# A change to a kernel

A Trainium2 kernel in raw Bass. Each change is traced through the code before it is run; then its result is given, and at the end why.

## The inputs

The reference program's inputs, by name, type and shape:

~~~text
x: float32 [2, 1024, 256]
ctx_1024: float32 [2, 77, 256]
mask_BxS2_bf0: bool [2, 77]
g_xattn: float32 [1]
g_ffn: float32 [1]
L0_xattn_wq: float32 [256, 256]
L0_xattn_bq: float32 [256]
L0_xattn_wk: float32 [256, 256]
L0_xattn_bk: float32 [256]
L0_xattn_wv: float32 [256, 256]
L0_xattn_bv: float32 [256]
L0_xattn_wo: float32 [256, 256]
L0_xattn_bo: float32 [256]
L0_ffn_Wr: float32 [256, 8]
L0_ffn_br: float32 [8]
L0_ffn_ln_g: float32 [256]
L0_ffn_ln_b: float32 [256]
L0_ffn_W1: float32 [8, 256, 1024]
L0_ffn_b1: float32 [8, 1024]
L0_ffn_W2: float32 [8, 1024, 256]
L0_ffn_b2: float32 [8, 256]
~~~

## The kernel

This version passes the check below. Parts that the changes do not touch are left out, as marked.

~~~python
from contextlib import ExitStack
import concourse.bass as bass
from concourse import mybir
F32 = mybir.dt.float32
BF16 = mybir.dt.bfloat16
I32 = mybir.dt.int32
U8 = mybir.dt.uint8
ALU = mybir.AluOpType
ACT = mybir.ActivationFunctionType
AX = mybir.AxisListType
B, S, D = 2, 1024, 256
H, DH = 16, 16
LK = 77
E, F = 8, 1024
T = B * S
NT = T // 128
TPB = NT // B
NS = NT + E - 1
NC = 10
HK = H * LK
PW = 520
NEG = -1.0e30
EPS = 1e-5
ROUND = 1.5 * 2.0 ** 30
CONST_COLS = [
    ("ident", 128), ("bdm", 8), ("causal", LK),
    ("w8", 8), ("w8m", 8), ("k128", 24), ("tri8", 64), ("iota23", NS), ("iota128", 128),
    ("pcol", 1), ("t1", NT), ("mhalf", 1),
]
CONST_AT = {}
_at = 0
for _n, _w in CONST_COLS:
    CONST_AT[_n] = (_at, _at + _w)
    _at += _w
CONST_W = _at
def chunk_head(c):
    return min((128 * c) // LK, H - 3)
class Queues:
    def __init__(self, sems):
        self.sems = sems
        self.items = {k: [] for k in sems}
        self.count = {k: 0 for k in sems}
        self.level = 0
    def put(self, eng, fn, *waits, inc=True):
        self.items[eng].append((fn, [w for w in waits if w is not None], inc, self.level))
        if inc:
            self.count[eng] += 1
        return (self.sems[eng], self.count[eng])
    def emit(self, name, eng, goes_on=None, otherwise=None):
        passed = {}
        arms = []
        for fn, waits, inc, level in self.items[name]:
            while len(arms) < level:
                arms.append(eng.If(goes_on(len(arms) + 1)))
                arms[-1].__enter__()
            need = {}
            for sem, v in waits:
                if passed.get(id(sem), 0) < v and need.get(id(sem), (None, 0))[1] < v:
                    need[id(sem)] = (sem, v)
# ... lines 60 to 71 left out
def flamingo(nc, x, ctx_in, mask, g_x, g_f, wq, bq, wk, bk, wv, bv, wo, bo,
             Wr, br, ln_g, ln_b, W1, b1, W2, b2, consts, sel, out):
    scratch = nc.dram_tensor("rows_dram", [T, PW], F32, kind="Internal").ap()
    x_rows = x.rearrange("b s d -> (b s) d")
    out_rows = out.rearrange("b s d -> (b s) d")
    with ExitStack() as ctx:
        def sb(name, shape, dt=F32):
            return ctx.enter_context(nc.sbuf_tensor(name, shape, dt))
        def sem(name):
            return ctx.enter_context(nc.semaphore(name))
        W1s = sb("W1s", [128, E * 2048])
        W2s = sb("W2s", [128, E * 2048])
        cst = sb("cst", [128, CONST_W])
        xs = sb("xs", [128, NT, D])
        wT = {n: sb(f"{n}T", [128, 2, D]) for n in ("wq", "wo")}
        bcol = sb("bcol", [128, 8])
        bob = sb("bob", [128, D])
        brb = sb("brb", [128, E])
        wrs = sb("wrs", [128, 2, E])
        gx = sb("gx", [128, 2])
        tg = sb("tg", [128, 2])
        maskr = sb("maskr", [128, B * LK], U8)
        valid = sb("valid", [128, B, LK])
        vm = sb("vm", [128, 18])
        pois = sb("pois", [128, 2 * B])
        cz = sb("cz", [128, 2 * B])
        vcol = sb("vcol", [128, B])
        Kbd = sb("Kbd", [128, B, 2, 8 * LK])
        VB = sb("VB", [128, B, NC, 51])
        bias0 = sb("bias0", [128, B, LK], BF16)
        identb = sb("identb", [128, 128], BF16)
        upperb = sb("upperb", [128, 128], BF16)
        iotab = sb("iotab", [128, 128], BF16)
        onesb = sb("onesb", [128, 128], BF16)
        st = sb("st", [128, 4, 8])
        mv1 = sb("mv1", [128, 4, 4])
        mv2 = sb("mv2", [128, 4, 8])
        XX = sb("XX", [128, 2, 4, 128])
        QT = sb("QT", [128, 2, 128])
        mx = sb("mx", [128, 2, H])
        Pb = sb("Pb", [128, 2, NC * 128])
        PT = sb("PT", [128, 2, NC, 128])
        rden = sb("rden", [128, 2, H])
        On = sb("On", [128, D])
        OT = sb("OT", [128, 2, 128])
        xl = sb("xl", [128, 2, D])
        xh = sb("xh", [128, 2, D])
        pay = sb("pay", [128, 3, PW])
        Lg = sb("Lg", [128, 2, 4, E])
        oh = sb("oh", [128, NT, E], BF16)
        idxg = sb("idxg", [128, NS], I32)
        idxs = sb("idxs", [128, NS], I32)
        slot_e = sb("slot_e", [128, NS + 1], I32)
        at = {"W1": [W1s, 6 * 2048], "W2": [W2s, 6 * 2048]}
        def stage(w, n, parts=128):
            buf, lo = at[w]
            at[w][1] = lo + n
            return buf[0:parts, lo:lo + n]
        wr4 = {n: stage("W1", 512).rearrange("p (k d) -> p k d", k=2) for n in ("wk", "wq", "wv", "wo")}
        for n in ("wk", "wv"):
            wT[n] = stage("W1", 512).rearrange("p (k d) -> p k d", k=2)
        bvb = stage("W1", D)
        vtmp = stage("W1", D, LK)
        scr = stage("W1", 320)
        selv = stage("W2", NC * 128, LK)
        bmask = stage("W2", NC * 51)
        ctxs = stage("W2", 512, LK).rearrange("p (b d) -> p b d", b=B)
        ctxT = stage("W2", 2 * B * LK).rearrange("p (k n) -> p k n", k=2)
        KT = stage("W2", 2 * B * LK).rearrange("p (m b k) -> p m b k", m=2, b=B)
        KV = stage("W2", 2 * B * LK).rearrange("p (m b k) -> p m b k", m=2, b=B)
        vnat = stage("W2", B * H * 17, LK).rearrange("p (b h w) -> p b h w", b=B, w=17)
        brow = stage("W2", 128, 8)
        KI = stage("W2", B * LK).rearrange("p (b k) -> p b k", b=B)
        upper = stage("W1", 128)
        kflat = Kbd[:, :, :, :].rearrange("p b m n -> p (b m n)")
        zin = [kflat[:, PW * n:PW * n + PW] for n in range(3)] + [pay[:, n, :] for n in range(3)]
        NZ = len(zin)
        yo = kflat[:, 3 * PW:3 * PW + 2 * D].rearrange("p (n w) -> p n w", n=2)
        b1c = kflat[:, 2100:2100 + 8 * NS].rearrange("p (c s) -> p c s", c=8)
        b1s = xs[0:E, 0:4, :].rearrange("p t d -> p (t d)")
        b2s = xs[0:E, 4, :]
        znT = XX[:, :, 0:2, :]
        dsp = xh[:, :, :].rearrange("p n d -> p (n d)")
        hA = Pb[:, :, 0:F]
        hT = PT[:, :, 0:8, :]
        def cv(name):
            a, b_ = CONST_AT[name]
            return cst[:, a:b_]
        ident = cv("ident")
        pS = ctx.enter_context(nc.psum_tensor("pS", [128, 4, 512], F32))
        pT = ctx.enter_context(nc.psum_tensor("pT", [128, 2, 512], F32))
        pA = ctx.enter_context(nc.psum_tensor("pA", [128, 512], F32))
        pB = ctx.enter_context(nc.psum_tensor("pB", [128, 512], F32))
        q = Queues({n: sem(f"s_{n}") for n in ("pe", "act", "dve", "pool", "sp")})
        put = q.put
        dsem = {}
        def load(eng, key, dst, src, *waits):
            s = dsem[key] = sem(f"d_{key}")
            put(eng, lambda e: e.dma_start(dst, src).then_inc(s, 16), *waits, inc=False)
            return (s, 16)
        def mm(o, l, r, *waits, start=True, stop=True, inc=True, skip=False):
            return put("pe", lambda e: e.matmul(o, l, r, start=start, stop=stop, skip_group_check=skip),
                       *waits, inc=inc)
        def tr(o, i, *waits, inc=True, idn=None):
            n = i.shape[0]
            idn = ident if idn is None else idn
            return put("pe", lambda e: e.transpose(o, i, idn[0:n, 0:n]), *waits, inc=inc)
        def cp(eng, o, i, *waits):
            if eng == "act":
                return put("act", lambda e: e.activation(o, i, ACT.Copy), *waits)
            return put(eng, lambda e: e.tensor_copy(o, i), *waits)
        def act(o, i, f, *waits, **kw):
            return put("act", lambda e: e.activation(o, i, f, **kw), *waits)
        def ts(eng, o, i, s1, s2, o0, o1, *waits):
            if o1 is None:
                return put(eng, lambda e: e.tensor_scalar(o, i, s1, None, o0), *waits)
            return put(eng, lambda e: e.tensor_scalar(o, i, s1, s2, o0, o1), *waits)
        def tt(eng, o, a, b_, op, *waits):
            return put(eng, lambda e: e.tensor_tensor(o, a, b_, op), *waits)
        def stt(o, a, s, b_, o0, o1, *waits):
            return put("dve", lambda e: e.scalar_tensor_tensor(out=o, in0=a, scalar=s, in1=b_, op0=o0, op1=o1),
                       *waits)
        def red(o, i, op, *waits):
            return put("dve", lambda e: e.tensor_reduce(o, i, AX.X, op), *waits)
        w_nat = {"wq": wq, "wk": wk, "wv": wv, "wo": wo}
        def load_w(eng, n):
            return load(eng, n, wr4[n], w_nat[n].rearrange("(k p) d -> p k d", p=128))
        def load_x(c):
            return load("sp", f"x{c}", xs[:, 4 * c:4 * c + 4, :],
                        x_rows[512 * c:512 * c + 512, :].rearrange("(t p) d -> p t d", p=128))
# ... lines 202 to 208 left out
        bqc, bkc, lgc, lbc = (bcol[:, 2 * j:2 * j + 2] for j in range(4))
# ... lines 210 to 221 left out
        d_wr = load("sp", "wr", wrs[:, :, :], Wr.rearrange("(k p) e -> p k e", p=128))
# ... lines 223 to 225 left out
        d_W1, d_W2 = [], []
        def load_expert(e_, *waits):
            d_W1.append(load("sp", f"W1_{e_}", W1s[:, 2048 * e_:2048 * e_ + 2048].rearrange("p (k f) -> p k f", k=2),
                             W1[e_].rearrange("(k p) f -> p k f", p=128), *waits))
            d_W2.append(load("sp", f"W2_{e_}", W2s[:, 2048 * e_:2048 * e_ + 2048].rearrange("p (k f) -> p k f", k=8),
                             W2[e_].rearrange("(k p) f -> p k f", p=128), *waits))
        for e_ in range(6):
            load_expert(e_)
# ... lines 234 to 242 left out
        free = {"A": None, "B": None, "S0": None, "S1": None, "T0": None, "T1": None}
        bank = {"A": pA, "B": pB, "S0": pS[:, 0, :], "S1": pS[:, 2, :], "T0": pT[:, 0, :], "T1": pT[:, 1, :]}
        def w_transposed(n, bk_, eng):
            for k in range(2):
                for m in range(2):
# ... lines 248 to 270 left out
        t_bcol = cp("dve", bcol[:, :], pB[:, 0:8], t)
# ... lines 272 to 289 left out
        def keys(b, m, eng):
            u = stt(KT[:, m, b, :], KI[:, b, :], kmean[:, 2 * m + b:2 * m + b + 1], KV[:, m, b, :], ALU.mult, ALU.add,
                    t_mean, t_inv)
            t_kbd[b, m] = tt(eng, Kbd[:, b, m, :].rearrange("p (j k) -> p j k", j=8),
                             KT[:, m, b, :].unsqueeze(1).broadcast_to([128, 8, LK]),
                             cv("bdm").unsqueeze(2).broadcast_to([128, 8, LK]), ALU.mult, u, d_cst)
        t_bias0 = {}
        def mask_bias(b):
            t = ts("dve", scr[:, 80:157], valid[:, b, :], -1.0, 1.0, ALU.mult, ALU.add, t_v, t_bias0.get(b - 1))
            t = tt("dve", scr[:, 160:160 + LK], scr[:, 80:157], cv("causal"), ALU.max, t, d_cst)
            t_bias0[b] = ts("dve", bias0[:, b, :], scr[:, 160:160 + LK], oma, None, ALU.mult, None, t, t_oma)
        def values():
            w_transposed("wv", "T1", "act")
            for b in range(B):
                for k in range(2):
                    t = mm(pB[0:LK, 256 * b:256 * b + 256], ctxT[:, k, LK * b:LK * b + LK], wT["wv"][:, k, :],
                           t_wT["wv"], t_ctxT, free["B"], start=(k == 0), stop=(k == 1), inc=(b == 1 and k == 1))
            t1 = None
            for b in range(B):
                u = tt("dve", vtmp, pB[0:LK, 256 * b:256 * b + 256], bvb[0:LK, :], ALU.add, t, d_bv, t1)
                free["B"] = u
                t1 = ts("dve", vnat[:, b, :, 0:16], vtmp.rearrange("p (h d) -> p h d", h=H),
                        vcol[0:LK, b:b + 1], None, ALU.mult, None, u, t_vc)
                t2 = cp("dve", vnat[:, b, :, 16:17], vcol[0:LK, b:b + 1].unsqueeze(1).broadcast_to([LK, H, 1]), t_vc)
            w_transposed("wo", "T0", "dve")
            for g in range(2):
                for c in range(5 * g, 5 * g + 5):
                    h0 = chunk_head(c)
                    t = mm(bank[f"T{g}"][:, 102 * (c - 5 * g):102 * (c - 5 * g) + 102].rearrange("p (b w) -> p b w", b=B),
                           selv[:, 128 * c:128 * c + 128], vnat[:, :, h0:h0 + 3, :].rearrange("p b h w -> p b (h w)"),
                           t2, d_sel, free[f"T{g}"], inc=(c == 5 * g + 4))
                u = tt("dve", VB[:, :, 5 * g:5 * g + 5, :],
                       bank[f"T{g}"][:, 0:510].rearrange("p (c b w) -> p b c w", c=5, b=B),
                       bmask.rearrange("p (c w) -> p c w", c=NC)[:, 5 * g:5 * g + 5, :].unsqueeze(1).broadcast_to(
                           [128, B, 5, 51]), ALU.mult, t, d_bm)
                free[f"T{g}"] = u
            return u
# ... lines 327 to 336 left out
        tok = {}
        mhalf = cv("mhalf")
        rsem = [sem(f"d_row{n}") for n in range(3)]
        def ln1(i):
            j = i % 4
            t = put("dve", lambda e: e.bn_stats(st[:, j, 0:6], xs[:, i, :]), d_x[i // 4])
            t = put("dve", lambda e: e.bn_aggr(mv1[:, j, 0:2], st[:, j, 0:6]), t)
            t = ts("pool", mv1[:, j, 2:3], mv1[:, j, 1:2], EPS, None, ALU.add, None, t)
            tok["r1", i] = tt("pool", mv1[:, j, 3:4], mv1[:, j, 2:3], mhalf, ALU.pow, t, d_cst)
        def ln1b_xh(i):
            j = i % 4
            tok["xh", i] = ts("dve", xh[:, i % 2, :], xs[:, i, :], mv1[:, j, 0:1], mv1[:, j, 3:4], ALU.subtract,
                              ALU.mult, tok["r1", i], tok.get(("xT_pe", i - 2)))
        def ln1b_xb(i):
            tok["xb", i] = tt("pool", xs[:, i, :], xs[:, i, :], bob[:, :], ALU.add, tok["xh", i], t_bo)
        def xx_pe(i, j):
            parts = [(0, i, "xT_pe", xh, ("xh", i))] if i < NT else []
            parts += [(2, j, "xlT_pe", xl, ("xl", j))] if j >= 0 else []
            for at, n, key, src, made in parts:
                for k in range(2):
                    t = tr(pA[:, 128 * (at + k):128 * (at + k) + 128], src[:, n % 2, 128 * k:128 * k + 128], tok[made],
                           free["A"], inc=(k == 1))
                tok[key, n] = t
            lo, hi = 128 * parts[0][0], 128 * parts[-1][0] + 256
            u = cp("act", XX[:, i % 2, :, :].rearrange("p k n -> p (k n)")[:, lo:hi], pA[:, lo:hi], t,
                   tok.get(("Q_pe", i - 2)), tok.get(("lg_pe", j - 2)))
            tok["xT", i] = tok["xlT", j] = free["A"] = u
        def q_pe(i):
            for m in range(2):
                o = (pA, bank["T0"])[m][:, 0:128]
                for k in range(2):
                    t = mm(o, wT["wq"][:, k, 128 * m:128 * m + 128], XX[:, i % 2, k, :], tok["xT", i],
                           free["AT"[m] + "0"[0:m]], t_wT["wq"], start=(k == 0), stop=(k == 1), inc=(k == 1))
                tok["Q", i, m] = free["AT"[m] + "0"[0:m]] = act(
                    QT[:, m, :], o, ACT.Identity, t, t_bcol, tok.get(("S_pe", i - 1, m)), bias=bqc[:, m:m + 1])
            tok["Q_pe", i] = t
        def s_pe(i, m):
            b, first = i // TPB, i % TPB == 0
            for n in range(2):
                o = pS[:, 2 * m + n, 0:308]
                t = mm(o, QT[:, m, :], Kbd[:, b, m, 308 * n:308 * n + 308], tok["Q", i, m], free[f"S{m}"], t_kbd[b, m],
                       stop=not first, inc=(n == 1 and not first))
                if first:
                    t = mm(o.rearrange("p (h k) -> p h k", h=4), identb[:, :],
                           bias0[:, b, :].unsqueeze(1).broadcast_to([128, 4, LK]), t_idb, t_bias0[b], start=False,
                           inc=(n == 1))
            tok["S_pe", i, m] = t
# ... lines 384 to 392 left out
        def sexp(i, m):
            p2 = Pb[:, i % 2, 616 * m:616 * m + 616]
            tok["P", i, m] = act(p2, p2, ACT.Exp, tok["Sm", i, m], scale=0.25)
# ... lines 396 to 412 left out
        def pv_pe(i):
            b = i // TPB
            for c in range(NC):
                n = min(128, HK - 128 * c)
                h0 = chunk_head(c)
                t = mm(pB[:, 17 * h0:17 * h0 + 51], PT[0:n, i % 2, c, :], VB[0:n, b, c, :], tok["PT", i, c // 4],
                       free["B"], t_vb, start=(c == 0), stop=(c == NC - 1), inc=(c == NC - 1), skip=True)
            tok["PV_pe", i] = t
        def norm(i):
            t = tok["PV_pe", i]
            o3 = pB[:, 0:272].rearrange("p (h w) -> p h w", h=H)
            t = ts("dve", rden[:, i % 2, :].unsqueeze(2), o3[:, :, 16:17], 1e-30, None, ALU.max, None, t)
            t = put("dve", lambda e: e.reciprocal(rden[:, i % 2, :], rden[:, i % 2, :]), t)
            tok["On", i] = free["B"] = tt(
                "dve", On[:, :].rearrange("p (h d) -> p h d", h=H), o3[:, :, 0:16],
                rden[:, i % 2, :].unsqueeze(2).broadcast_to([128, H, 16]), ALU.mult, t, tok.get(("OT_pe", i - 1)))
        def ot_pe(i):
            for k in range(2):
                t = tr(pA[:, 128 * k:128 * k + 128], On[:, 128 * k:128 * k + 128], tok["On", i], free["A"],
                       inc=(k == 1))
            tok["OT_pe", i] = t
            tok["OT", i] = free["A"] = cp("act", OT[:, :, :].rearrange("p k n -> p (k n)"), pA[:, 0:256], t,
                                          tok.get(("pr_pe", i - 1)))
        def pr_pe(i):
            for k in range(2):
                t = mm(pB[:, 0:256], OT[:, k, :], wT["wo"][:, k, :], tok["OT", i], free["B"], t_wT["wo"],
                       start=(k == 0), stop=(k == 1), inc=(k == 1))
            tok["pr_pe", i] = t
# ... lines 441 to 457 left out
        def x2row(i):
            b, first = i // TPB, i % TPB == 0
            pc = pois[:, 2 * b + (0 if first else 1):2 * b + (1 if first else 2)]
            tok["px2", i] = act(pay[:, i % 3, 256:512], xs[:, i, :], ACT.Identity, tok["x2", i], t_pois,
                                tok.get(("row", i - 3)), bias=pc)
        def xlrow(i):
            tok["xl", i] = ts("dve", xl[:, i % 2, :], xs[:, i, :], mv2[:, i % 4, 0:1], mv2[:, i % 4, 3:4], ALU.subtract,
                              ALU.mult, tok["rp", i], tok.get(("xlT_pe", i - 2)), tok.get(("z", i - 2)))
        def zrow(i):
            tok["z", i] = act(pay[:, i % 3, 0:256], xl[:, i % 2, :], ACT.Copy, tok["r2", i], tok["xl", i],
                              tok.get(("row", i - 3)), scale=mv2[:, i % 4, 6:7])
        def rt_pe(i):
            o = bank["T1"][:, 0:E]
            for k in range(2):
                t = mm(o, XX[:, i % 2, 2 + k, :], wrs[:, k, :], tok["xlT", i], free["T1"], d_wr, start=(k == 0),
                       stop=(k == 1), inc=(k == 1))
            tok["lg_pe", i] = t
            tok["lg", i] = free["T1"] = tt("dve", Lg[:, i % 2, 0, :], o, brb[:, :], ALU.add, t, d_br,
                                           tok.get(("gate", i - 2)))
        def router(i):
            L0, L1, L2, L3 = (Lg[:, i % 2, n, :] for n in range(4))
            t = red(L3[:, 0:1], L0, ALU.max, tok["lg", i])
            t = ts("dve", L0, L0, L3[:, 0:1], None, ALU.subtract, None, t)
            tok["L0", i] = t
            t = stt(L2, L0, 0.0, cv("w8"), ALU.is_equal, ALU.mult, t)
            t = red(L3[:, 2:3], L2, ALU.max, t)
            t = stt(L3[:, 3:4], L3[:, 2:3], 8.0, L3[:, 2:3], ALU.is_lt, ALU.mult, t)
            tok["oh", i] = ts("dve", oh[:, i, :], cv("w8m"), L3[:, 3:4], None, ALU.is_equal, None, t)
        def gexp(i):
            tok["ge", i] = act(Lg[:, i % 2, 1, :], Lg[:, i % 2, 0, :], ACT.Exp, tok["L0", i],
                               accum_out=Lg[:, i % 2, 3, 1:2])
        def gate(i):
            L3, p = Lg[:, i % 2, 3, :], pay[:, i % 3, :]
            t = put("dve", lambda e: e.reciprocal(L3[:, 4:5], L3[:, 1:2]), tok["ge", i])
            t = ts("dve", p[:, 512:513], L3[:, 4:5], tg[:, 1:2], None, ALU.mult, None, t, tok.get(("row", i - 3)))
            tok["gate", i] = t
            s = rsem[i % 3]
            put("pool", lambda e: e.dma_start(scratch[128 * i:128 * i + 128, :], p).then_inc(s, 16), t,
                tok["z", i], tok["px2", i], t_pad, inc=False)
            tok["row", i] = (s, 16 * (i // 3 + 1))
# ... lines 498 to 503 left out
        ln1(1)
        ln1(2)
        t_bo = ts("pool", bob[:, :], bob[:, :], tg[:, 0:1], None, ALU.mult, None, d_bo, t_tg)
        ln1b_xb(0)
        xx_pe(0, -1)
        q_pe(0)
        for n in range(NT + 3):
            here, prev, att, rtr = n < NT, 0 <= n - 1 < NT, 0 <= n - 2 < NT, 0 <= n - 3 < NT
            if here:
                s_pe(n, 0)
                smax(n, 0)
            if att:
                ot_pe(n - 2)
            if here:
# ... lines 518 to 568 left out
                rt_pe(n - 3)
        router(NT - 1)
        gexp(NT - 1)
        gate(NT - 1)
        for e_ in (6, 7):
            load_expert(e_, t_vb, t_upb, t_pois, t_bias0[1], t_kbd[1, 1], t_kbd[0, 1], *t_wT.values())
        d_b1 = load("sp", "b1", b1s, b1, tok["px2", 3], tok["z", 3])
        d_b2 = load("sp", "b2", b2s, b2, tok["px2", 4], tok["z", 4])
        t_oh = tok["oh", NT - 1]
        rk = pS[:, 0, 0:128].rearrange("p (i e) -> p i e", e=E)
        cnt = pT[:, 0, 0:E]
        for i in range(NT):
            t = mm(cnt, onesb[:, :], oh[:, i, :], t_oh, t_one, free["T0"], start=(i == 0), stop=(i == NT - 1),
                   inc=(i == NT - 1))
        t_cnt = t
        t = mm(rk, upperb[:, :], oh[:, :, :], t_upb, free["S0"], stop=False, inc=False, skip=True)
        for n in range(1, NT):
            t = mm(rk[:, n:NT, :], onesb[:, :], oh[:, 0:NT - n, :], start=False, stop=(n == NT - 1),
# ... lines 587 to 603 left out
        t_rank = red(rank, rk3, ALU.add, u)
# ... lines 605 to 607 left out
        pos, rr, s128 = dsp[:, 32:48], dsp[:, 48:64], dsp[:, 64:80]
        t = tt("dve", base3, oh[:, :, :], base.unsqueeze(1).broadcast_to([128, NT, E]), ALU.mult, t)
        t = red(pos, base3, ALU.add, t)
        t_pos = tt("dve", pos, pos, rank, ALU.add, t, t_rank)
        t = ts("dve", s128, pos, -63.5, ROUND, ALU.add, ALU.add, t_pos)
        t_s = ts("dve", s128, s128, ROUND, None, ALU.subtract, None, t)
        t_rr = tt("dve", rr, pos, s128, ALU.subtract, t_s)
        ohs = w0[:, 704:704 + NT * NS].rearrange("p (i s) -> p i s", s=NS)
        t_ohs = tt("dve", ohs, s128.unsqueeze(2).broadcast_to([128, NT, NS]),
                   kk[:, 0:NS].unsqueeze(1).broadcast_to([128, NT, NS]), ALU.is_equal, t_s)
        R = XX[:, :, :, :].rearrange("p a b c -> p (a b c)").bitcast(BF16)[:, 0:NT * 2 * NS].rearrange(
            "p (i v s) -> p i v s", v=2, s=NS)
        t_R0 = act(R[:, :, 0, :], ohs, ACT.Copy, t_ohs, tok["Q_pe", NT - 1], tok["lg_pe", NT - 1], scale=cv("pcol"))
        t_R1 = tt("pool", R[:, :, 1, :], ohs, cv("t1").unsqueeze(2).broadcast_to([128, NT, NS]), ALU.mult, t_ohs,
                  tok["Q_pe", NT - 1], tok["lg_pe", NT - 1])
        ohr = Pb[:, 1, :].bitcast(BF16)[:, 0:NT * 128].rearrange("p (i r) -> p i r", r=128)
        ids = pT[:, 1, 0:2 * NS]
        for i in range(NT):
            t = ts("dve", ohr[:, i, :], iotab[:, :], rr[:, i:i + 1], None, ALU.is_equal, None, t_rr, t_iob,
                   tok["PT_pe", NT - 1])
            t_ids = mm(ids, ohr[:, i, :], R[:, i, :, :].rearrange("p v s -> p (v s)"), t, t_R0, t_R1, free["T1"],
# ... lines 629 to 636 left out
        t = ts("dve", emp, idf, 128.0, 8192.0, ALU.is_lt, ALU.mult, t)
        t_is = stt(idxs[:, :], idf, -128.0, emp, ALU.add, ALU.add, t)
        cs = w0[:, 1072:1072 + NS * E].rearrange("p (s e) -> p s e", e=E)
        t = tt("dve", cs, ends.unsqueeze(1).broadcast_to([128, NS, E]),
               cv("iota23").unsqueeze(2).broadcast_to([128, NS, E]), ALU.is_le, t_ends)
        ef = dsp[:, 96:96 + NS]
        t = red(ef, cs, ALU.add, t)
        t_ef = ts("dve", ef, ef, float(E - 1), None, ALU.min, None, t)
        cp("dve", slot_e[:, NS:NS + 1], ends[:, E - 1:E], t_ends)
        t_se = cp("dve", slot_e[:, 0:NS], ef, t_ef)
        ohe = dsp[0:E, 120:120 + NS]
        t_ohe = ts("dve", ohe, ef[0:E, :], cv("pcol")[0:E, :], None, ALU.is_equal, None, t_ef)
        for c in range(8):
            t = mm(pS[:, 2, NS * c:NS * c + NS], b1s[:, 128 * c:128 * c + 128], ohe, t_ohe, d_b1, free["S1"],
                   inc=(c == 7))
        t_b1 = cp("dve", kflat[:, 2100:2100 + 8 * NS], pS[:, 2, 0:8 * NS], t, tok["S_pe", NT - 1, 1])
        free["S0"], free["S1"] = t_b1, t_b1
        regs = {}
        gsem = [sem(f"d_g{n}") for n in range(NZ)]
        osem = [sem(f"d_o{n}") for n in range(2)]
        def gather(s):
            put("pool", lambda e: e.indirect_dma_start(
                zin[s % NZ], None, scratch, bass.IndirectOffsetOnAxis(ap=idxg[:, s:s + 1], axis=0)
            ).then_inc(gsem[s % NZ], 16), t_ig, *last_row, tok.get(("y", s - NZ)), tok.get(("zT_pe", s - NZ)),
                tok["S_pe", NT - 1, 1], inc=False)
            tok["g", s] = (gsem[s % NZ], 16 * (s // NZ + 1))
        def zT_pe(s):
            for k in range(2):
                t = tr(pA[:, 128 * k:128 * k + 128], zin[s % NZ][:, 128 * k:128 * k + 128], tok["g", s], free["A"],
                       inc=(k == 1))
            tok["zT_pe", s] = t
            for k in range(2):
                u = ts("dve", znT[:, s % 2, k, :], pA[:, 128 * k:128 * k + 128], lgc[:, k:k + 1], lbc[:, k:k + 1],
                       ALU.mult, ALU.add, t, tok.get(("h_pe", s - 2, 1)), tok["lg_pe", NT - 1], t_bcol)
            tok["zT", s] = free["A"] = u
        def h_pe(s, n):
            bk_ = f"S{s % 2}"
            o = pS[:, 2 * (s % 2) + n, :]
            if n == 0:
                def ld(e):
                    regs[s] = e.value_load(slot_e[0:1, s:s + 1], min_val=0, max_val=E - 1)
                put("pe", ld, t_se, inc=False)
            def m2(k):
                return lambda e: e.matmul(o, znT[:, s % 2, k, :],
                                          W1s[:, bass.ds(regs[s] * 2048 + (1024 * k + 512 * n), 512)],
                                          start=(k == 0), stop=(k == 1))
            wts = d_W1 if s == 0 else []
            put("pe", m2(0), tok["zT", s], free[f"h{s % 2}{n}"], *wts, inc=False)
            t = tok["h_pe", s, n] = put("pe", m2(1))
            w = tok.get(("hT_pe", s - 2, n))
            u = cp("act" if n == 0 else "dve", hA[:, s % 2, 512 * n:512 * n + 512], o, t, w, t_ids)
            tok["h", s, n] = free[f"h{s % 2}{n}"] = u
        def hT_pe(s, n):
            bk_ = f"T{n}"
            for c in range(4):
                t = tr(bank[bk_][:, 128 * c:128 * c + 128], hA[:, s % 2, 512 * n + 128 * c:512 * n + 128 * c + 128],
                       tok["h", s, n], free[bk_], inc=(c == 3))
            tok["hT_pe", s, n] = t
            w = tok.get(("y_pe", s - 2))
            for c in range(4):
                o, i_ = hT[:, s % 2, 4 * n + c, :], bank[bk_][:, 128 * c:128 * c + 128]
                bc = b1c[:, 4 * n + c, s:s + 1]
                if n == 0:
                    u = act(o, i_, ACT.Relu, t, w, t_b1, bias=bc)
                else:
                    u = ts("dve", o, i_, bc, 0.0, ALU.add, ALU.max, t, w, t_b1)
            tok["hT", s, n] = free[bk_] = u
        def y_pe(s):
            o = pB[:, 0:256]
            mm(o, ohe[:, s:s + 1].broadcast_to([E, 128]), b2s, t_ohe, d_b2, free["B"], stop=False, inc=False)
            def m2(c):
                return lambda e: e.matmul(o, hT[:, s % 2, c, :],
                                          W2s[:, bass.ds(regs[s] * 2048 + 256 * c, 256)],
                                          start=False, stop=(c == 7))
            wts = d_W2 if s == 0 else []
            for c in range(8):
                t = put("pe", m2(c), tok["hT", s, c // 4], *wts, inc=(c == 7))
            tok["y_pe", s] = t
            zi = zin[s % NZ]
            tok["y", s] = free["B"] = stt(yo[:, s % 2, :], o, zi[:, 512:513], zi[:, 256:512], ALU.mult, ALU.add, t,
                                          tok.get(("o", s - 2)))
            put("pool", lambda e: e.indirect_dma_start(
                out_rows, bass.IndirectOffsetOnAxis(ap=idxs[:, s:s + 1], axis=0), yo[:, s % 2, :], None,
                bounds_check=T - 1, oob_is_err=False).then_inc(osem[s % 2], 16), tok["y", s], t_is, inc=False)
            tok["o", s] = (osem[s % 2], 16 * (s // 2 + 1))
        for n in range(2):
            free[f"h0{n}"], free[f"h1{n}"] = free["S0"], free["S1"]
        for s in range(4):
            gather(s)
        zT_pe(0)
        h_pe(0, 0)
        h_pe(0, 1)
        zT_pe(1)
        used = {}
        def load_used(name):
            def ld(e):
                used[name] = e.value_load(slot_e[0:1, NS:NS + 1], min_val=NT, max_val=NS)
            return ld
        for name in ("pe", "act", "dve", "pool"):
            put(name, load_used(name), t_se, inc=False)
        for s in range(NS):
            q.level = max(0, s - NT + 1)
            if s + 1 < NS:
                h_pe(s + 1, 0)
            hT_pe(s, 0)
            if s + 1 < NS:
                h_pe(s + 1, 1)
            hT_pe(s, 1)
            if s + 2 < NS:
                zT_pe(s + 2)
            if s + 4 < NS:
                gather(s + 4)
            y_pe(s)
        put("pool", lambda e: e.nop(), tok["o", NS - 1], tok["o", NS - 2], inc=False)
        def goes_on(name):
            return lambda n: used[name] > NT + n - 1
        def no_more(e, n):
            for s in (NT + n - 3, NT + n - 2):
                e.wait_ge(*tok["o", s])
            for s in range(NT + n - 1, min(NT + n + 3, NS)):
                e.wait_ge(*tok["g", s])
        block = ctx.enter_context(nc.Block())
        @block.sync
        def _(e):
            q.emit("sp", e)
        @block.gpsimd
        def _(e):
            q.emit("pool", e, goes_on("pool"), no_more)
        @block.scalar
        def _(e):
            q.emit("act", e, goes_on("act"))
        @block.vector
        def _(e):
            q.emit("dve", e, goes_on("dve"))
        @block.tensor
        def _(e):
            q.emit("pe", e, goes_on("pe"))
def constants():
# ... lines 775 to 777 left out
    def put(name, v):
        a, b_ = CONST_AT[name]
        c[:, a:b_] = v
# ... lines 781 to 790 left out
    sel[:, NC * 128:NC * 179] = bm.reshape(128, -1)
    sel[:, NC * 179:] = p[:, None] < p[None, :]
    put("causal", np.arange(LK)[None, :] > p[:, None])
    put("w8", 8 - np.arange(8)[None, :])
    put("w8m", (8 - np.arange(8)[None, :]) % 8)
    put("k128", 128 * np.arange(24)[None, :])
    put("tri8", (np.arange(8)[None, :] <= np.arange(8)[:, None]).reshape(1, 64))
    put("iota23", np.arange(NS)[None, :])
    put("iota128", p[None, :])
    put("pcol", p[:, None])
    put("t1", 1 + np.arange(NT)[None, :])
    put("mhalf", -0.5)
    return c, sel
_INS = ["x", "ctx_1024", "mask_BxS2_bf0", "g_xattn", "g_ffn", "L0_xattn_wq", "L0_xattn_bq", "L0_xattn_wk",
        "L0_xattn_bk", "L0_xattn_wv", "L0_xattn_bv", "L0_xattn_wo", "L0_xattn_bo", "L0_ffn_Wr", "L0_ffn_br",
        "L0_ffn_ln_g", "L0_ffn_ln_b", "L0_ffn_W1", "L0_ffn_b1", "L0_ffn_W2", "L0_ffn_b2"]
def kernel(**inputs):
    import numpy as _np
    import concourse.bacc as _bacc
    from concourse import mybir as _mybir
    from concourse.bass_utils import run_bass_kernel_spmd as _run
    nc = _bacc.Bacc("TRN2", target_bir_lowering=False, num_devices=1)
# ... lines 813 to 815 left out
    for name, a in named:
        arrays[f"in_{name}_dram"] = a
        args.append(nc.dram_tensor(f"in_{name}_dram", a.shape, _mybir.dt.from_np(a.dtype), kind="ExternalInput").ap())
    args.append(nc.dram_tensor("out_0_dram", (B, S, D), F32, kind="ExternalOutput").ap())
# ... lines 820 to 823 left out
~~~

## The check

Each version is built for the chip and then run in the instruction-level simulator with its race detector on. The run must end, and the outputs must be finite and agree with the reference within bounds. A version can fail by a data race, a semaphore race, a deadlock, NaN or inf, wrong values, a read of memory that it has not written, or a refusal by the build. The simulator fills memory that was never written with NaN and refuses most reads of bytes that still belong to an earlier tile.

## Change 1, to the kernel above

~~~diff
--- before.py
+++ after.py
@@ -2,6 +2,7 @@
 import concourse.bass as bass
 from concourse import mybir
 F32 = mybir.dt.float32
+F32R = mybir.dt.float32r
 BF16 = mybir.dt.bfloat16
 I32 = mybir.dt.int32
 U8 = mybir.dt.uint8
@@ -25,7 +26,7 @@
 CONST_COLS = [
     ("ident", 128), ("bdm", 8), ("causal", LK),
     ("w8", 8), ("w8m", 8), ("k128", 24), ("tri8", 64), ("iota23", NS), ("iota128", 128),
-    ("pcol", 1), ("t1", NT), ("mhalf", 1),
+    ("pcol", 1), ("p32", 1), ("t1", NT), ("mhalf", 1),
 ]
 CONST_AT = {}
 _at = 0
@@ -75,53 +76,60 @@
     x_rows = x.rearrange("b s d -> (b s) d")
     out_rows = out.rearrange("b s d -> (b s) d")
     with ExitStack() as ctx:
-        def sb(name, shape, dt=F32):
-            return ctx.enter_context(nc.sbuf_tensor(name, shape, dt))
+        tiles_only = ExitStack()
+        def sb(name, shape, dt=F32, to=ctx):
+            return to.enter_context(nc.sbuf_tensor(name, shape, dt))
+        def sbt(name, shape, dt=F32):
+            return sb(name, shape, dt, tiles_only)
         def sem(name):
             return ctx.enter_context(nc.semaphore(name))
         W1s = sb("W1s", [128, E * 2048])
         W2s = sb("W2s", [128, E * 2048])
         cst = sb("cst", [128, CONST_W])
-        xs = sb("xs", [128, NT, D])
-        wT = {n: sb(f"{n}T", [128, 2, D]) for n in ("wq", "wo")}
         bcol = sb("bcol", [128, 8])
-        bob = sb("bob", [128, D])
-        brb = sb("brb", [128, E])
-        wrs = sb("wrs", [128, 2, E])
-        gx = sb("gx", [128, 2])
-        tg = sb("tg", [128, 2])
-        maskr = sb("maskr", [128, B * LK], U8)
-        valid = sb("valid", [128, B, LK])
-        vm = sb("vm", [128, 18])
-        pois = sb("pois", [128, 2 * B])
-        cz = sb("cz", [128, 2 * B])
-        vcol = sb("vcol", [128, B])
-        Kbd = sb("Kbd", [128, B, 2, 8 * LK])
-        VB = sb("VB", [128, B, NC, 51])
-        bias0 = sb("bias0", [128, B, LK], BF16)
-        identb = sb("identb", [128, 128], BF16)
-        upperb = sb("upperb", [128, 128], BF16)
-        iotab = sb("iotab", [128, 128], BF16)
-        onesb = sb("onesb", [128, 128], BF16)
-        st = sb("st", [128, 4, 8])
-        mv1 = sb("mv1", [128, 4, 4])
-        mv2 = sb("mv2", [128, 4, 8])
-        XX = sb("XX", [128, 2, 4, 128])
-        QT = sb("QT", [128, 2, 128])
-        mx = sb("mx", [128, 2, H])
-        Pb = sb("Pb", [128, 2, NC * 128])
-        PT = sb("PT", [128, 2, NC, 128])
-        rden = sb("rden", [128, 2, H])
-        On = sb("On", [128, D])
-        OT = sb("OT", [128, 2, 128])
-        xl = sb("xl", [128, 2, D])
-        xh = sb("xh", [128, 2, D])
-        pay = sb("pay", [128, 3, PW])
-        Lg = sb("Lg", [128, 2, 4, E])
-        oh = sb("oh", [128, NT, E], BF16)
         idxg = sb("idxg", [128, NS], I32)
         idxs = sb("idxs", [128, NS], I32)
         slot_e = sb("slot_e", [128, NS + 1], I32)
+        ohe = sb("ohe", [128, NS], BF16)
+        b96 = sb("b96", [96, F + D], BF16)
+        pay = sbt("pay", [128, 3, PW])
+        Kbd = sbt("Kbd", [128, B, 2, 8 * LK])
+        xs = sbt("xs", [128, NT, D])
+        wT = {n: sbt(f"{n}T", [128, 2, D]) for n in ("wq", "wo")}
+        bob = sbt("bob", [128, D])
+        brb = sbt("brb", [128, E])
+        wrs = sbt("wrs", [128, 2, E])
+        gx = sbt("gx", [128, 2])
+        tg = sbt("tg", [128, 2])
+        maskr = sbt("maskr", [128, B * LK], U8)
+        valid = sbt("valid", [128, B, LK])
+        vm = sbt("vm", [128, 18])
+        pois = sbt("pois", [128, 2 * B])
+        cz = sbt("cz", [128, 2 * B])
+        vcol = sbt("vcol", [128, B])
+        VB = sbt("VB", [128, B, NC, 51])
+        bias0 = sbt("bias0", [128, B, LK], BF16)
+        identb = sbt("identb", [128, 128], BF16)
+        upperb = sbt("upperb", [128, 128], BF16)
+        iotab = sbt("iotab", [128, 128], BF16)
+        onesb = sbt("onesb", [128, 128], BF16)
+        st = sbt("st", [128, 4, 8])
+        mv1 = sbt("mv1", [128, 4, 4])
+        mv2 = sbt("mv2", [128, 4, 8])
+        XX = sbt("XX", [128, 4, 128])
+        QT = sbt("QT", [128, 2, 128])
+        mx = sbt("mx", [128, 2, H])
+        Pb = sbt("Pb", [128, 2, NC * 128])
+        PT = sbt("PT", [128, 2, NC, 128])
+        rden = sbt("rden", [128, 2, H])
+        On = sbt("On", [128, D])
+        OT = sbt("OT", [128, 2, 128])
+        xl = sbt("xl", [128, 2, D])
+        xh = sbt("xh", [128, 2, D])
+        Lg = sbt("Lg", [128, 2, 4, E])
+        oh = sbt("oh", [128, NT, E], BF16)
+        dsp = xh[:, :, :].rearrange("p n d -> p (n d)")
+        bst = xs[0:96, 0:5, :].rearrange("p t d -> p (t d)")
         at = {"W1": [W1s, 6 * 2048], "W2": [W2s, 6 * 2048]}
         def stage(w, n, parts=128):
             buf, lo = at[w]
@@ -143,17 +151,6 @@
         brow = stage("W2", 128, 8)
         KI = stage("W2", B * LK).rearrange("p (b k) -> p b k", b=B)
         upper = stage("W1", 128)
-        kflat = Kbd[:, :, :, :].rearrange("p b m n -> p (b m n)")
-        zin = [kflat[:, PW * n:PW * n + PW] for n in range(3)] + [pay[:, n, :] for n in range(3)]
-        NZ = len(zin)
-        yo = kflat[:, 3 * PW:3 * PW + 2 * D].rearrange("p (n w) -> p n w", n=2)
-        b1c = kflat[:, 2100:2100 + 8 * NS].rearrange("p (c s) -> p c s", c=8)
-        b1s = xs[0:E, 0:4, :].rearrange("p t d -> p (t d)")
-        b2s = xs[0:E, 4, :]
-        znT = XX[:, :, 0:2, :]
-        dsp = xh[:, :, :].rearrange("p n d -> p (n d)")
-        hA = Pb[:, :, 0:F]
-        hT = PT[:, :, 0:8, :]
         def cv(name):
             a, b_ = CONST_AT[name]
             return cst[:, a:b_]
@@ -358,14 +355,14 @@
                            free["A"], inc=(k == 1))
                 tok[key, n] = t
             lo, hi = 128 * parts[0][0], 128 * parts[-1][0] + 256
-            u = cp("act", XX[:, i % 2, :, :].rearrange("p k n -> p (k n)")[:, lo:hi], pA[:, lo:hi], t,
-                   tok.get(("Q_pe", i - 2)), tok.get(("lg_pe", j - 2)))
+            u = cp("act", XX[:, :, :].rearrange("p k n -> p (k n)")[:, lo:hi], pA[:, lo:hi], t,
+                   tok.get(("Q_pe", i - 1)), tok.get(("lg_pe", j - 1)))
             tok["xT", i] = tok["xlT", j] = free["A"] = u
         def q_pe(i):
             for m in range(2):
                 o = (pA, bank["T0"])[m][:, 0:128]
                 for k in range(2):
-                    t = mm(o, wT["wq"][:, k, 128 * m:128 * m + 128], XX[:, i % 2, k, :], tok["xT", i],
+                    t = mm(o, wT["wq"][:, k, 128 * m:128 * m + 128], XX[:, k, :], tok["xT", i],
                            free["AT"[m] + "0"[0:m]], t_wT["wq"], start=(k == 0), stop=(k == 1), inc=(k == 1))
                 tok["Q", i, m] = free["AT"[m] + "0"[0:m]] = act(
                     QT[:, m, :], o, ACT.Identity, t, t_bcol, tok.get(("S_pe", i - 1, m)), bias=bqc[:, m:m + 1])
@@ -469,7 +466,7 @@
         def rt_pe(i):
             o = bank["T1"][:, 0:E]
             for k in range(2):
-                t = mm(o, XX[:, i % 2, 2 + k, :], wrs[:, k, :], tok["xlT", i], free["T1"], d_wr, start=(k == 0),
+                t = mm(o, XX[:, 2 + k, :], wrs[:, k, :], tok["xlT", i], free["T1"], d_wr, start=(k == 0),
                        stop=(k == 1), inc=(k == 1))
             tok["lg_pe", i] = t
             tok["lg", i] = free["T1"] = tt("dve", Lg[:, i % 2, 0, :], o, brb[:, :], ALU.add, t, d_br,
@@ -507,7 +504,26 @@
         ln1b_xb(0)
         xx_pe(0, -1)
         q_pe(0)
+        def biases(step):
+            if step == 0:
+                t = put("pool", lambda e: e.memset(bst, 0.0), tok["px2", 4], tok["xl", 4])
+                for g in range(3):
+                    rows = bst[32 * g:32 * g + E, :]
+                    tok["b", g] = [load("sp", f"b1_{g}", rows[:, 0:F], b1, t), load("sp", f"b2_{g}", rows[:, F:F + D], b2, t)]
+            if step == 1:
+                tok["b96"] = cp("act", b96[:, :], bst, *(d for g in range(3) for d in tok["b", g]))
+                for g in (1, 2):
+                    r = slice(32 * g, 32 * g + 32)
+                    tok["b", g] = tt("dve", bst[r, :], bst[r, :], b96[r, :], ALU.subtract, tok["b96"])
+            if step in (2, 3):
+                for g in range(step - 1, 3):
+                    r = slice(32 * g, 32 * g + 32)
+                    tok["b", g] = cp("act", b96[r, :], bst[r, :], tok["b", g])
+                    if step == 2 and g == 2:
+                        tok["b", g] = tt("dve", bst[r, :], bst[r, :], b96[r, :], ALU.subtract, tok["b", g])
         for n in range(NT + 3):
+            if n in (8, 11, 13, 15):
+                biases((8, 11, 13, 15).index(n))
             here, prev, att, rtr = n < NT, 0 <= n - 1 < NT, 0 <= n - 2 < NT, 0 <= n - 3 < NT
             if here:
                 s_pe(n, 0)
@@ -572,8 +588,6 @@
         gate(NT - 1)
         for e_ in (6, 7):
             load_expert(e_, t_vb, t_upb, t_pois, t_bias0[1], t_kbd[1, 1], t_kbd[0, 1], *t_wT.values())
-        d_b1 = load("sp", "b1", b1s, b1, tok["px2", 3], tok["z", 3])
-        d_b2 = load("sp", "b2", b2s, b2, tok["px2", 4], tok["z", 4])
         t_oh = tok["oh", NT - 1]
         rk = pS[:, 0, 0:128].rearrange("p (i e) -> p i e", e=E)
         cnt = pT[:, 0, 0:E]
@@ -615,7 +629,7 @@
         ohs = w0[:, 704:704 + NT * NS].rearrange("p (i s) -> p i s", s=NS)
         t_ohs = tt("dve", ohs, s128.unsqueeze(2).broadcast_to([128, NT, NS]),
                    kk[:, 0:NS].unsqueeze(1).broadcast_to([128, NT, NS]), ALU.is_equal, t_s)
-        R = XX[:, :, :, :].rearrange("p a b c -> p (a b c)").bitcast(BF16)[:, 0:NT * 2 * NS].rearrange(
+        R = XX[:, :, :].rearrange("p b c -> p (b c)").bitcast(BF16)[:, 0:NT * 2 * NS].rearrange(
             "p (i v s) -> p i v s", v=2, s=NS)
         t_R0 = act(R[:, :, 0, :], ohs, ACT.Copy, t_ohs, tok["Q_pe", NT - 1], tok["lg_pe", NT - 1], scale=cv("pcol"))
         t_R1 = tt("pool", R[:, :, 1, :], ohs, cv("t1").unsqueeze(2).broadcast_to([128, NT, NS]), ALU.mult, t_ohs,
@@ -644,74 +658,99 @@
         t_ef = ts("dve", ef, ef, float(E - 1), None, ALU.min, None, t)
         cp("dve", slot_e[:, NS:NS + 1], ends[:, E - 1:E], t_ends)
         t_se = cp("dve", slot_e[:, 0:NS], ef, t_ef)
-        ohe = dsp[0:E, 120:120 + NS]
-        t_ohe = ts("dve", ohe, ef[0:E, :], cv("pcol")[0:E, :], None, ALU.is_equal, None, t_ef)
-        for c in range(8):
-            t = mm(pS[:, 2, NS * c:NS * c + NS], b1s[:, 128 * c:128 * c + 128], ohe, t_ohe, d_b1, free["S1"],
-                   inc=(c == 7))
-        t_b1 = cp("dve", kflat[:, 2100:2100 + 8 * NS], pS[:, 2, 0:8 * NS], t, tok["S_pe", NT - 1, 1])
-        free["S0"], free["S1"] = t_b1, t_b1
+        t_ohe = ts("dve", ohe[0:96, :], ef[0:96, :], cv("p32")[0:96, :], None, ALU.is_equal, None, t_ef)
+        free["S0"], free["S1"] = t_rank, None
+        tiles_only.close()
+        zin = [sb(f"zin{n}", [128, PW]) for n in range(6)]
+        NZ = len(zin)
+        yo = sb("yo", [128, 2, D])
+        hA = [sb(f"hA{n}", [128, 512]) for n in range(3)]
+        znf = sb("znf", [128, D])
+        hT = [sb(f"hT{n}", [128, F], F32R) for n in range(2)]
+        zn = [[sb(f"zn{n}{a}", [128, D], F32R) for n in range(2)] for a in range(2)]
+        W1p = [[[sb(f"W1p{a}{k}{n}", [128, 512], F32R) for n in range(2)] for k in range(2)] for a in range(2)]
+        W2p = [[sb(f"W2p{a}{c}", [128, D], F32R) for c in range(8)] for a in range(2)]
         regs = {}
         gsem = [sem(f"d_g{n}") for n in range(NZ)]
         osem = [sem(f"d_o{n}") for n in range(2)]
         def gather(s):
             put("pool", lambda e: e.indirect_dma_start(
-                zin[s % NZ], None, scratch, bass.IndirectOffsetOnAxis(ap=idxg[:, s:s + 1], axis=0)
+                zin[s % NZ][:, :], None, scratch, bass.IndirectOffsetOnAxis(ap=idxg[:, s:s + 1], axis=0)
             ).then_inc(gsem[s % NZ], 16), t_ig, *last_row, tok.get(("y", s - NZ)), tok.get(("zT_pe", s - NZ)),
                 tok["S_pe", NT - 1, 1], inc=False)
             tok["g", s] = (gsem[s % NZ], 16 * (s // NZ + 1))
+        tiles_done = [tok["px2", NT - 1], tok["xl", NT - 1], tok["z", NT - 1], tok["xlT_pe", NT - 1], tok["pr_pe", NT - 1],
+                      tok["PV_pe", NT - 1], tok["OT_pe", NT - 1], tok["lg_pe", NT - 1], tok["xb", NT - 1], t_ids, t_ohe,
+                      t_is, t_se, tok["b", 1], tok["b", 2]]
         def zT_pe(s):
             for k in range(2):
                 t = tr(pA[:, 128 * k:128 * k + 128], zin[s % NZ][:, 128 * k:128 * k + 128], tok["g", s], free["A"],
                        inc=(k == 1))
             tok["zT_pe", s] = t
             for k in range(2):
-                u = ts("dve", znT[:, s % 2, k, :], pA[:, 128 * k:128 * k + 128], lgc[:, k:k + 1], lbc[:, k:k + 1],
-                       ALU.mult, ALU.add, t, tok.get(("h_pe", s - 2, 1)), tok["lg_pe", NT - 1], t_bcol)
-            tok["zT", s] = free["A"] = u
+                u = act(znf[:, 128 * k:128 * k + 128], pA[:, 128 * k:128 * k + 128], ACT.Identity, t,
+                        tok.get(("zl", s - 1)), t_ids, scale=lgc[:, k:k + 1], bias=lbc[:, k:k + 1])
+            free["A"] = u
+            hi, lo = (v[:, :] for v in zn[s % 2])
+            t = cp("pool", hi, znf[:, :], u, tok.get(("h_pe", s - 2, 1)), t_ids)
+            tok["zl", s] = tt("pool", lo, znf[:, :], hi, ALU.subtract, t)
+        def reg(name, s):
+            def ld(e):
+                regs[name, s] = e.value_load(slot_e[0:1, s:s + 1], min_val=0, max_val=E - 1)
+            put(name, ld, t_se, inc=False)
+        def high_low(s, n, W, at, w, hi, lo, low_by, first, *waits):
+            done = tiles_done if s == 0 else []
+            def src(name):
+                return W[:, bass.ds(regs[name, s] * 2048 + at, w)]
+            t = put("act", lambda e: e.activation(hi, src("act"), ACT.Copy), *waits, *done, *(first if s == 0 else []))
+            return put(low_by, lambda e: e.tensor_tensor(lo, src(low_by), hi, ALU.subtract), t, *waits, *done,
+                       *(first if s == 0 else []))
+        def split_W1(s, n):
+            if n == 0:
+                for name in ("act", "dve", "pool"):
+                    reg(name, s)
+            for k in range(2):
+                tok["W1", s, n, k] = high_low(s, n, W1s, 1024 * k + 512 * n, 512, W1p[0][k][n][:, :], W1p[1][k][n][:, :],
+                                              ("dve", "pool")[k], d_W1, tok.get(("h_pe", s - 1, n)))
+        def split_W2(s):
+            for c in range(8):
+                tok["W2", s, c] = high_low(s, c, W2s, 256 * c, 256, W2p[0][c][:, :], W2p[1][c][:, :], "dve", d_W2,
+                                           tok.get(("y_pe", s - 1, c // 4)))
         def h_pe(s, n):
-            bk_ = f"S{s % 2}"
             o = pS[:, 2 * (s % 2) + n, :]
+            mm(o, ohe[0:96, s:s + 1].broadcast_to([96, 128]), b96[:, 512 * n:512 * n + 512], t_ohe, tok["b", 1],
+               tok["b", 2], free[f"h{s % 2}{n}"], stop=False, inc=False)
+            for k in range(2):
+                for a, b_ in ((0, 0), (0, 1), (1, 0)):
+                    t = mm(o, zn[s % 2][a][:, 128 * k:128 * k + 128], W1p[b_][k][n][:, :], tok["zl", s],
+                           tok["W1", s, n, k], start=False, stop=(k == 1 and a == 1), inc=(k == 1 and a == 1))
+            tok["h_pe", s, n] = t
+        def h_relu(s, n):
+            o, w = pS[:, 2 * (s % 2) + n, :], hA[(2 * s + n) % 3][:, :]
+            was = tok.get(("hT_pe", (2 * s + n - 3) // 2, (2 * s + n - 3) % 2))
             if n == 0:
-                def ld(e):
-                    regs[s] = e.value_load(slot_e[0:1, s:s + 1], min_val=0, max_val=E - 1)
-                put("pe", ld, t_se, inc=False)
-            def m2(k):
-                return lambda e: e.matmul(o, znT[:, s % 2, k, :],
-                                          W1s[:, bass.ds(regs[s] * 2048 + (1024 * k + 512 * n), 512)],
-                                          start=(k == 0), stop=(k == 1))
-            wts = d_W1 if s == 0 else []
-            put("pe", m2(0), tok["zT", s], free[f"h{s % 2}{n}"], *wts, inc=False)
-            t = tok["h_pe", s, n] = put("pe", m2(1))
-            w = tok.get(("hT_pe", s - 2, n))
-            u = cp("act" if n == 0 else "dve", hA[:, s % 2, 512 * n:512 * n + 512], o, t, w, t_ids)
+                u = act(w, o, ACT.Relu, tok["h_pe", s, n], was, t_ids)
+            else:
+                u = ts("dve", w, o, 0.0, None, ALU.max, None, tok["h_pe", s, n], was, t_ids)
             tok["h", s, n] = free[f"h{s % 2}{n}"] = u
         def hT_pe(s, n):
             bk_ = f"T{n}"
             for c in range(4):
-                t = tr(bank[bk_][:, 128 * c:128 * c + 128], hA[:, s % 2, 512 * n + 128 * c:512 * n + 128 * c + 128],
+                t = tr(bank[bk_][:, 128 * c:128 * c + 128], hA[(2 * s + n) % 3][:, 128 * c:128 * c + 128],
                        tok["h", s, n], free[bk_], inc=(c == 3))
             tok["hT_pe", s, n] = t
-            w = tok.get(("y_pe", s - 2))
-            for c in range(4):
-                o, i_ = hT[:, s % 2, 4 * n + c, :], bank[bk_][:, 128 * c:128 * c + 128]
-                bc = b1c[:, 4 * n + c, s:s + 1]
-                if n == 0:
-                    u = act(o, i_, ACT.Relu, t, w, t_b1, bias=bc)
-                else:
-                    u = ts("dve", o, i_, bc, 0.0, ALU.add, ALU.max, t, w, t_b1)
-            tok["hT", s, n] = free[bk_] = u
+            hi, lo = (v[:, 512 * n:512 * n + 512] for v in hT)
+            u = cp("act", hi, bank[bk_], t, tok.get(("y_pe", s - 1, n)), t_ids)
+            tok["hT", s, n] = free[bk_] = tt("dve", lo, bank[bk_], hi, ALU.subtract, u)
         def y_pe(s):
             o = pB[:, 0:256]
-            mm(o, ohe[:, s:s + 1].broadcast_to([E, 128]), b2s, t_ohe, d_b2, free["B"], stop=False, inc=False)
-            def m2(c):
-                return lambda e: e.matmul(o, hT[:, s % 2, c, :],
-                                          W2s[:, bass.ds(regs[s] * 2048 + 256 * c, 256)],
-                                          start=False, stop=(c == 7))
-            wts = d_W2 if s == 0 else []
+            mm(o, ohe[0:96, s:s + 1].broadcast_to([96, 128]), b96[:, F:F + D], t_ohe, free["B"], stop=False, inc=False)
             for c in range(8):
-                t = put("pe", m2(c), tok["hT", s, c // 4], *wts, inc=(c == 7))
-            tok["y_pe", s] = t
+                for a, b_ in ((0, 0), (0, 1), (1, 0)):
+                    t = mm(o, hT[a][:, 128 * c:128 * c + 128], W2p[b_][c][:, :], tok["hT", s, c // 4],
+                           tok["W2", s, c], start=False, stop=(c == 7 and a == 1), inc=(c % 4 == 3 and a == 1))
+                if c % 4 == 3:
+                    tok["y_pe", s, c // 4] = t
             zi = zin[s % NZ]
             tok["y", s] = free["B"] = stt(yo[:, s % 2, :], o, zi[:, 512:513], zi[:, 256:512], ALU.mult, ALU.add, t,
                                           tok.get(("o", s - 2)))
@@ -723,10 +762,16 @@
             free[f"h0{n}"], free[f"h1{n}"] = free["S0"], free["S1"]
         for s in range(4):
             gather(s)
+        split_W1(0, 0)
         zT_pe(0)
+        split_W1(0, 1)
         h_pe(0, 0)
         h_pe(0, 1)
+        h_relu(0, 0)
+        h_relu(0, 1)
+        split_W1(1, 0)
         zT_pe(1)
+        split_W1(1, 1)
         used = {}
         def load_used(name):
             def ld(e):
@@ -738,12 +783,19 @@
             q.level = max(0, s - NT + 1)
             if s + 1 < NS:
                 h_pe(s + 1, 0)
+            split_W2(s)
             hT_pe(s, 0)
+            if s + 2 < NS:
+                split_W1(s + 2, 0)
             if s + 1 < NS:
                 h_pe(s + 1, 1)
             hT_pe(s, 1)
+            if s + 1 < NS:
+                h_relu(s + 1, 0)
+                h_relu(s + 1, 1)
             if s + 2 < NS:
                 zT_pe(s + 2)
+                split_W1(s + 2, 1)
             if s + 4 < NS:
                 gather(s + 4)
             y_pe(s)
@@ -798,6 +850,7 @@
     put("iota23", np.arange(NS)[None, :])
     put("iota128", p[None, :])
     put("pcol", p[:, None])
+    put("p32", np.where((p < 96) & (p % 32 < 8), p % 32, -1)[:, None])
     put("t1", 1 + np.arange(NT)[None, :])
     put("mhalf", -0.5)
     return c, sel
~~~

### Trace

1. Hunks in order.
 - `F32R`, and constant column `p32` (`CONST_W` 486 to 487).
 - SBUF tensors split into kept ones (`ctx`) and `tiles_only`, with new `ohe` and `b96`. `XX` loses its double buffer. The aliases `kflat`, `zin`, `b1c` and others go.
 - `xx_pe`, `q_pe` and `rt_pe` use the single `XX`, with waits on i-1 and j-1.
 - `biases(step)` runs at n = 8, 11, 13, 15 on `bst` (in `xs`) and `b96`. The old bias loads go.
 - `R` is a view of the smaller `XX`.
 - `tiles_only.close()`, then new tensors over the freed bytes. Weights, `zn` and `hT` are split high/low in F32R. `h_relu` and new order in the slot loop follow.

2. Space, in bytes. Kept: 131072 (W1s, W2s) + 1948 + 32 + 92 + 92 + 96 + 46 + 2560 = 135938. Tiles: `pay` 6240, `Kbd` 9856, `xs` 16384, `wT` 4096, `bob` 1024, `brb` to `vcol` 994, `VB` 4080, `bias0` 308, four bf16 tables 1024, `st/mv1/mv2` 320, `XX` 2048, `QT` 1024, `mx` 128, `Pb` and `PT` 20480, `rden` 128, `On` and `OT` 2048, `xl` and `xh` 4096, `Lg` 256, `oh` 256, giving 74790. The total is 210728. The Trainium skill's SBUF page gives about 208 KiB usable. Some 2,100 bytes remain, more than padding of the few odd-sized tensors takes. Second phase: 12480 + 2048 + 6144 + 1024 + 8192 + 4096 + 16384 + 16384 = 66752, under 74790.

3. Offsets from the freed base: `zin` 0..12480, `yo` to 14528, `hA` to 20672, `znf` to 21696, `hT` to 29888, `zn` to 33984, `W1p` to 50368, `W2p` to 66752. Old: `pay` 0..6240, `Kbd` to 16096, `xs` to 32480, `wT` from there, `XX` near 44300, `Pb` about 47500..57800, `PT` to 68000, `xh` after 72000. So `dsp` and `oh` stay clear of every new tensor.

4. Does a gather overwrite `pay` or `Kbd` too early? It waits `*last_row` (the DMA reads of `pay`) and `tok["S_pe", NT - 1, 1]`, the last reader of `Kbd`. All six `zin` lie within those two. Closed.

5. Do the other new writes wait for the old readers? At s = 0 both instructions of `high_low` carry `*done`, which is `tiles_done`. It names the last `px2`, `xl`, `z`, `xlT_pe`, `pr_pe`, `PV_pe`, `OT_pe`, `lg_pe`, `xb`, then `t_ids`, `t_ohe`, `t_is`, `t_se` and the bias copies. `split_W1(0, 0)` is put before `zT_pe(0)`, so ACT, DVE and Pool have each passed those waits before ACT writes `znf` or Pool writes `zn`. `hA` and `hT` writes follow h_pe(0), which needs `tok["W1", 0, ...]`. `R` and `ohr` are read by the matmuls behind `t_ids`. `cs` is read before `t_se` on DVE. Ordered.

6. `znf` at 20672 overlaps the end of `bst` (16096..21216). Can the last bias copy still read it? `tok["b", 2]` is in `tiles_done`, passed by ACT beforehand. Nothing is open there.

7. `biases`. Step 0: memset of 96 partitions of `xs` tiles 0..4 after `px2` 4 and `xl` 4. Semaphore counts cover tiles 0..3, whose puts came earlier on the same engines. Whether `px2` 4 is put before n = 8 lies in left-out lines; the printed pipeline puts tile n-3 = 4 at n = 7. Six DMAs wait the memset, each with its own semaphore. Step 1: `b96` = bf16(b) on all 96 rows, then rows 32..63 and 64..95 of `bst` become remainders. Step 2: both groups are copied, and group 2 is reduced again. Step 3: group 2 is copied. In steps 1 to 3 each access waits the previous `tok["b", g]` or, for the subtractions of step 1, `tok["b96"]`. Rows end as high, middle and low parts; the rest are zero.

8. Is `ohe` right? `p32` is p%32 for the first 8 of each 32 under 96, else -1. `ef` is 0..7, as min with E-1 gives. So exactly three rows match and their sum is b. K = 96 with bf16 on both sides is legal, and the step-0 stationary existed before.

9. Single `XX`. xx_pe(i, j) writes after `Q_pe` i-1 and `lg_pe` j-1. If j = n-3, the rt_pe of j-1 was put at the end of the previous iteration (`rt_pe(n - 3)` ends the body), so the token exists. The exact call of xx_pe is left out. `R` needs 16*46 = 736 bf16 of 1024.

10. PSUM. `free["S1"]` becomes None: could h_pe(1, 0) overwrite scores in bank 2 still being read? PE earlier executed pv_pe(15), which depends on `PT`, on exp, and on the DVE pass over the scores. It also waits W1(1,0), behind `t_se` of DVE. Banks 0 and 1 carry `t_rank`. Bank T1 holds `ids`, read before `t_is`, which h_pe(0) waits for through W1(0). `free[bk_]` is the DVE subtraction, itself after the ACT copy, so the two readers of a bank are serial.

11. Slot loop. s = 0: h_pe(1,0) needs W1(1,0) and zl(1), put in the prelude. split_W1(2,0) waits h_pe(1,0), put just before. h_relu(1,1) uses hA[(3)%3 = 0] and waits hT_pe(0,0), put before. Middle, s = 9: W2(9,c) waits y_pe(8,c//4), which exists; hT high waits y_pe(8,n); zn[11%2] waits h_pe(9,1). Last, s = 22: the guards drop s+1, s+2 and s+4. Every wait names an earlier put, so program order is a valid order and no cycle arises.

12. Reuse of `znf`: ACT waits `zl` s-1, the second Pool read. Low parts of W1p wait the same h_pe as the high parts, or follow the high copy that did. `y_pe` counts on c = 3 and c = 7 after the last product of each, matching `c // 4`.

13. Registers: split_W1(s, 0) loads act, dve and pool before split_W1 and split_W2(s) use them. Arms nest, so an outer load serves an inner use. `no_more` waits only DMAs, whose set is unchanged.

14. Operands. Pool touches only SBUF. The hT low part takes one PSUM input and one SBUF input. F32R operands are written under that dtype by ACT, DVE or Pool. Groups start with the bias matmul (`start` default) and the rest have `start=False`; `stop` comes on the last product. Dropped low-by-low products are far below the result, so values should hold.

15. One point rests on the builder: the first-phase lambdas emit after `tiles_only.close()`, with handles whose addresses are already set. No printed line shows a refusal. The riskiest access is the W1p/W2p write over `Pb`, `PT` and `XX`; `*done` closes it. A pass is forecast, with the reused memory and unseen lines as remaining risk.

Verdict before the run: it passes the check (chance of passing: 77 in 100).

### Result

The version passed the check.

## Why change 1 passed

A near version failed with a data race:

~~~text
RaceCondition: Serialization hazard (Pool instruction with Q7 core 2 reading SBUF partitions 32-47 then Pool instruction with Q7 core 0 reading SBUF partitions 32-47): the earlier instruction is Pool instruction #120 and engine Pool is only synchronized with Pool instructions through #118 when the current instruction issues; two Q7 cores both reading, or both writing, the same 16 SBUF partitions at the same time can corrupt data and hang the Pool engine (seen on trn2 hardware). Make the Pool engine wait for the earlier instruction's completion before it issues the current one.
Earlier instruction:
[cut]
~~~

From that version to this one:

~~~diff
--- before.py
+++ after.py
@@ -515,5 +515,5 @@
                 for g in (1, 2):
                     r = slice(32 * g, 32 * g + 32)
-                    tok["b", g] = tt("pool", bst[r, :], bst[r, :], b96[r, :], ALU.subtract, tok["b96"])
+                    tok["b", g] = tt("dve", bst[r, :], bst[r, :], b96[r, :], ALU.subtract, tok["b96"])
             if step in (2, 3):
                 for g in range(step - 1, 3):
@@ -521,5 +521,5 @@
                     tok["b", g] = cp("act", b96[r, :], bst[r, :], tok["b", g])
                     if step == 2 and g == 2:
-                        tok["b", g] = tt("pool", bst[r, :], bst[r, :], b96[r, :], ALU.subtract, tok["b", g])
+                        tok["b", g] = tt("dve", bst[r, :], bst[r, :], b96[r, :], ALU.subtract, tok["b", g])
         for n in range(NT + 3):
             if n in (8, 11, 13, 15):
~~~

The fragile place is `biases`: for g = 1 and 2 it subtracts on slices that start at partition 32 or 64. The printed line that keeps it right is `tok["b", g] = tt("dve", bst[r, :], bst[r, :], b96[r, :], ALU.subtract, ...)`.

The near version had `tt("pool", ...)` there. In a Pool instruction the Q7 cores count from the operand's start partition (a settled fact), so with `r` = 32..63 core 0 takes partitions 32-47. In an instruction that starts at partition 0, core 2 takes them. The message names that pair and says Pool was synchronized only through #118, while the earlier instruction is #120. `tok["b96"]` comes from an ACT copy and need not cover a later Pool instruction. Instruction #120 is likely a 128-partition one, such as an `xb` or `ln1` step; the message does not name it. The rule that both may not read, or both write, the 16 partitions at once comes from the message. The second changed line has the same form at starts 64 (core 0 against core 4); no run shows it separately.

On DVE there are no Q7 cores. Both SBUF inputs start in the same quadrant, as the Trainium skill's VectorE page asks. The printed Pool compute operands left, including the `bst` memset, start at partition 0.

On a chip. No chip run of this version is shown, and a pass in the simulator leaves that open.

The trace in hindsight. The forecast was right, but the trace never reached the place that nearly broke. Step 7 ordered the `biases` accesses through `tok["b", g]`, and step 14 checked only that "Pool touches only SBUF". Neither asked how Pool's cores map to slices starting at 32 or 64, nor why those subtractions are on DVE.

The byte sums recount to 135938, 74790, 210728 and 66752.

Steps 4, 5, 7, 9 and 10 lean on left-out lines: `last_row`, `w0`, where `px2` is put, the `xx_pe` call, `smax` and the lines between `t_ids` and `t_is`. The result settles, for the simulator, the space margin of step 2, the memory reuse of steps 4 to 6, and the closing of `tiles_only` before emission in step 15.

To carry over. When an added instruction works on a slice starting at partition 32 or 64, check its engine: on Pool, core 0 takes the slice's first 16 partitions, so between it and a Pool instruction starting at 0 that also reads them, or also writes them, there must be a completion wait or an explicit drain.
